# A change to a kernel

A Trainium2 kernel in raw Bass. Each change is traced through the code before it is run; then its result is given, and at the end why.

## The kernel

This version passes the check below. Parts that the changes do not touch are left out, as marked.

~~~python
from contextlib import ExitStack
import concourse.bass as bass
from concourse import mybir
ALU = mybir.AluOpType
ACT = mybir.ActivationFunctionType
F32 = mybir.dt.float32
BF16 = mybir.dt.bfloat16
I32 = mybir.dt.int32
AX = mybir.AxisListType.X
P = 128
CREDIT = 2
DEEP = 4
EPS = 1e-5
DROPPED = -1e30
def wait_all(eng, passed, *waits):
    for sem, value in waits:
        eng.wait_ge(sem, value)
    eng.sem_inc(passed, 1)
class Steps:
    def __init__(self, eng, sem, base, passed=None):
        self.eng, self.sem, self.base, self.n, self.passed = eng, sem, base, 0, passed
    def then(self, ins):
        ins.then_inc(self.sem, 1)
        self.n += 1
        if self.passed is not None:
            wait_all(self.eng, self.passed, (self.sem, self.base + self.n))
        else:
            self.eng.wait_ge(self.sem, self.base + self.n)
# ... lines 29 to 32 left out
        self.nc, self.t, self.B, self.S, self.D = nc, t, B, S, D
        self.T = S // P
        self.H = ctx.enter_context(nc.sbuf_tensor("H", [P, B, self.T, D], F32))
        self.kept_h = nc.dram_tensor("kept_h", [P, B, self.T, D], F32)
        self.ident = ctx.enter_context(nc.sbuf_tensor("ident", [P, P], F32))
        self.used = []
    def semaphore(self, ctx, name):
        sem = ctx.enter_context(self.nc.semaphore(name))
# ... lines 41 to 50 left out
    D = shape[-1]
    st.then(nc.vector.reduce_sum(total, x, axis=AX))
# ... lines 53 to 55 left out
    return nc.vector.reduce_sum(total, square, axis=AX)
def token_stage(net, X):
    nc, t, B, S, D, T = net.nc, net.t, net.B, net.S, net.D, net.T
# ... lines 59 to 65 left out
    with ExitStack() as ctx:
        def sb(name, shape, dt=F32):
            return ctx.enter_context(nc.sbuf_tensor(name, shape, dt))
        def sem(name):
            return net.semaphore(ctx, name)
# ... lines 71 to 87 left out
        rstd = sb("rstd", [P, NT])
        cen = sb("cen", SHAPE)
        sq = sb("sq", SHAPE)
        h = [sb(f"h{k}", SHAPE) for k in range(2)]
        z = [ctx.enter_context(nc.psum_tensor(f"z{k}", SHAPE, F32)) for k in range(2)]
        tab_ps = ctx.enter_context(nc.psum_tensor("tab_ps", [P, NK, D], F32))
        sum_ps = ctx.enter_context(nc.psum_tensor("sum_ps", [KW, 1], F32))
        loaded = sem("loaded")
        set_up = sem("set_up")
# ... lines 97 to 193 left out
            def normalise(p, k, turn, following=None):
                xr = X[:, bass.ds(p * 2, 2)].rearrange("p b t d -> p (b t) d")
                hr = h[k][:]
                st = Steps(dve, dve_step, p * STEPS, passed=dve_passed)
                dve.wait_ge(z_ready, p + 1)
                for n, (src, dst) in enumerate(((z[k][:], hr), (hr, xr), (xr, xr))):
                    centre_and_variance(nc, st, src, total[:], cen[:], sq[:], SHAPE).then_inc(var_ready, 1)
                    if following is not None and n < 2:
                        one_hot(*following, range(n * NK // 2, (n + 1) * NK // 2))
                    dve.wait_ge(rstd_ready, p * 3 + (n + 1))
                    if n == 0 and not (isinstance(turn, int) and turn == 0):
                        dve.wait_ge(h_kept[k], turn * 16)
                    st.then(nc.vector.tensor_tensor(dst, cen[:], rstd[:].unsqueeze(2).to_broadcast(SHAPE), ALU.mult))
                    if n == 2:
                        dve.sem_inc(x_scaled, 1)
                    if n == 0:
                        g, b = affine[:, n, :], affine[:, n + 1, :]
                        st.then(nc.vector.tensor_tensor(dst, dst, g.unsqueeze(1).to_broadcast(SHAPE), ALU.mult))
                        st.then(nc.vector.tensor_tensor(dst, dst, b.unsqueeze(1).to_broadcast(SHAPE), ALU.add))
                        dve.sem_inc(h_ready, 1)
                assert st.n == STEPS
# ... lines 215 to 226 left out
        def _(pe):
# ... lines 228 to 231 left out
            for tile in range(NK):
                last = nc.tensor.matmul(tab_ps[:, tile, :], emb[:, tile, :], weff[:, tile, :], start=True, stop=True)
            last.then_inc(tables_ready, 1)
            pe.wait_ge(table_split, 4)
            def project(p, k):
# ... lines 237 to 239 left out
                for m in range(NT):
                    for tile in range(NK):
                        for part in range(3):
                            last = nc.tensor.matmul(z[k][:, m, :], hot[k][:, tile, m * P:(m + 1) * P],
# ... lines 244 to 260 left out
RING = 8
# ... lines 262 to 264 left out
ON_POOL = (0, 4, 8, 12)
def states_in_order(NS):
    return [n for n in range(NS) if n not in ON_POOL] + list(ON_POOL)
def mamba_stage(net, X, layer):
    nc, t, B, S, D, T = net.nc, net.t, net.B, net.S, net.D, net.T
    NC, NS = t["m_A_log"].shape[2:4]
    R = t["m_dtproj_w"].shape[1]
# ... lines 272 to 276 left out
    BY_VECTOR = states_in_order(NS)[:NV]
    place = {n: j for j, n in enumerate(states_in_order(NS))}
    L = layer
    with ExitStack() as ctx:
        def sb(name, shape, dt=F32):
            return ctx.enter_context(nc.sbuf_tensor(f"m{L}_{name}", shape, dt))
        def sem(name):
            return net.semaphore(ctx, f"m{L}_{name}")
        def bank(name, *shape):
            return ctx.enter_context(nc.psum_tensor(f"m{L}_{name}", [P, *shape], F32))
# ... lines 287 to 302 left out
        sq = sb("sq", [P, T, D])
        ssq = sb("ssq", [P, T])
        rstd = sb("rstd", [P, T])
        xn = sb("xn", [P, T, 2, D])
        xT = sb("xT", [P, S + 3])
# ... lines 308 to 322 left out
        c_rows = [nc.dram_tensor(f"m{L}_c_rows{k}", [NP, S], F32) for k in range(2)]
# ... lines 324 to 330 left out
        Y = bank("Y", NC, S)
        dA = bank("dA", SLOTS, S)
        loaded, pads, w_step, weights_ready = sem("loaded"), sem("pads"), sem("w_step"), sem("weights_ready")
        decay_ready = sem("decay_ready")
        sq_ready, ssq_ready, var_eps, rstd_ready = sem("sq_ready"), sem("ssq_ready"), sem("var_eps"), sem("rstd_ready")
        xn_ready, xT_ps_ready, xT_ready = sem("xn_ready"), sem("xT_ps_ready"), sem("xT_ready")
# ... lines 337 to 350 left out
        def rows(eng, first, body):
            first()
            body(0, 0, False, True, True)
            with eng.Fori(0, B // 2 - 2) as i:
                for k in range(2):
                    body(i * 2 + (k + 1), 1 - k, True, True, True)
            body(B - 3, 1, True, True, True)
            body(B - 2, 0, True, True, False)
            body(B - 1, 1, True, False, False)
        LOADS = 12
        SCANS = NC * RING
        @block.sync
        def _(sp):
# ... lines 364 to 393 left out
            def first():
# ... lines 395 to 404 left out
        def _(pool):
# ... lines 406 to 446 left out
            def first():
# ... lines 448 to 469 left out
        def _(act):
# ... lines 471 to 482 left out
            def normalise(r):
                wait_all(act, act_passed, (rstd_ready, r + 1), (xT_ps_ready, r))
                for m in range(T):
                    last = nc.scalar.activation(xn[:, m], row(r)[:, m].unsqueeze(1).to_broadcast([P, 2, D]), ACT.Identity,
                                                scale=rstd[:, m:m + 1])
                last.then_inc(xn_ready, 1)
            def copy_xT(r):
                act.wait_ge(xT_ps_ready, r + 1)
                act.wait_ge(proj_ready, r * 4)
                nc.scalar.copy(xT[0:D, 2:S + 2], W1[0:D, :])
                nc.scalar.copy(xT[D:2 * D, 3:S + 3], W1[D:2 * D, :]).then_inc(xT_ready, 1)
            def stage(r, pieces):
                act.wait_ge(silu_done, r)
                for j in pieces:
                    act.wait_ge(proj_ready, r * 4 + (j + 1))
                    bias = conv_b[:, j:j + 1] if j < NC else 0.0
# ... lines 499 to 544 left out
            def first():
# ... lines 546 to 593 left out
        def _(dve):
# ... lines 595 to 660 left out
            def first():
# ... lines 662 to 691 left out
        def _(pe):
# ... lines 693 to 695 left out
            def transpose(r):
                pe.wait_ge(xn_ready, r + 1)
                pe.wait_ge(dt_ps_read, r * NC)
                for m in range(T):
                    last = nc.tensor.transpose(W1[:, m * P:(m + 1) * P], xn[:, m].rearrange("p a d -> p (a d)"), net.ident[:])
                last.then_inc(xT_ps_ready, 1)
            def project_u(r, c):
# ... lines 703 to 705 left out
                for pair in range(2):
                    last = nc.tensor.matmul((W0, W1)[c][:], w_u[:, pair, c * P:(c + 1) * P],
# ... lines 708 to 714 left out
            def project_ssm(r, k):
                pe.wait_ge(silu_done, r + 1)
                pe.wait_ge(staged, r * 4 + 4)
                for c in range(NC):
                    last = nc.tensor.matmul(W1[:], w_x[:, c, :], u[k][:, c, :], start=(c == 0), stop=(c == NC - 1))
# ... lines 720 to 741 left out
            def sum_state(r, n):
# ... lines 743 to 745 left out
                for c in range(NC):
                    last = nc.tensor.matmul(Y[:, c, :], net.ident[:], hC[place[n] % 2][:, c, :], start=(n == BY_VECTOR[0]),
                                            stop=False)
                last.then_inc(summed, 1)
            def sum_pool_state(r, n, c):
                j = ON_POOL.index(n)
                pe.wait_ge(pool_hc_ready, r * NP + (j + 1))
                last = nc.tensor.matmul(Y[:, c, :], net.ident[:], hC_pool[j % 2][:, c, :], start=False, stop=(n == ON_POOL[-1]))
                if c == NC - 1:
                    last.then_inc(pool_summed, 1)
            def output(r, more):
# ... lines 757 to 762 left out
                for m in range(T):
                    for c in range(NC):
                        last = nc.tensor.matmul(W0[:, m * D:(m + 1) * D], yg[:, c, m * P:(m + 1) * P], w_out[:, c, :],
                                                start=(c == 0), stop=(c == NC - 1))
                last.then_inc(out_ready, 1)
            def first():
# ... lines 769 to 811 left out
def mamba_end_stage(net, X):
    nc, t, B, S, D, T = net.nc, net.t, net.B, net.S, net.D, net.T
    G = 4 if B % 4 == 0 else 2
    GROUPS = B // G
    SHAPE = [P, G * T, D]
    with ExitStack() as ctx:
        def sb(name, shape, dt=F32):
            return ctx.enter_context(nc.sbuf_tensor(f"e_{name}", shape, dt))
        def sem(name):
            return net.semaphore(ctx, f"e_{name}")
# ... lines 822 to 824 left out
        total, rstd = sb("total", [P, G * T]), sb("rstd", [P, G * T])
        sq_x, sq = sb("sq_x", SHAPE), sb("sq", SHAPE)
        v, cen, w = sb("v", SHAPE), sb("cen", SHAPE), sb("w", SHAPE)
        kept = [sb(f"kept{k}", SHAPE) for k in range(2)]
        kept_loaded = [sem(f"kept_loaded{k}") for k in range(2)]
        loaded, set_up, dve_step, pool_step = sem("loaded"), sem("set_up"), sem("dve_step"), sem("pool_step")
# ... lines 831 to 835 left out
        def rows(tensor, i):
            return tensor[:, bass.ds(i * G, G)].rearrange("p b t d -> p (b t) d")
# ... lines 838 to 928 left out
def experts_stage(net, name, final_out):
    nc, t, B, S, D, T = net.nc, net.t, net.B, net.S, net.D, net.T
    E = t[f"{name}_gate"].shape[1]
# ... lines 932 to 935 left out
    RING = 4
    XC = 4
    EARLY = LEAD // PER
    PARTS = 3 * E
    F = D - 1
    final = final_out is not None
    with ExitStack() as ctx:
        def sb(n, shape, dt=F32):
            return ctx.enter_context(nc.sbuf_tensor(f"{name}_{n}", shape, dt))
        def sem(n):
            return net.semaphore(ctx, f"{name}_{n}")
        def bank(n, *shape):
            return ctx.enter_context(nc.psum_tensor(f"{name}_{n}", [P, *shape], F32))
# ... lines 949 to 959 left out
        both = sb("both", [P, D])
        half = sb("half", [P, T])
        total, rstd = sb("total", [P, T]), sb("rstd", [P, T])
        cen, sq = sb("cen", [P, T, D]), sb("sq", [P, T, D])
        xn = [sb(f"xn{k}", [P, T, 2, D]) for k in range(2)]
        x_kept = [sb(f"x_kept{k}", [P, T, D]) for k in range(2)]
        xT = [sb(f"xT{k}", [P, S]) for k in range(2)]
# ... lines 967 to 983 left out
        loaded, set_up, made = sem("loaded"), sem("set_up"), sem("made")
        ln_step, gate_step, out_step = sem("ln_step"), sem("gate_step"), sem("out_step")
        root_step, store_step = sem("root_step"), sem("store_step")
        var_ready, rstd_ready, xn_ready, x_kept_ready = sem("var_ready"), sem("rstd_ready"), sem("xn_ready"), sem("x_kept_ready")
        xT_ps_ready, xT_ready, gates_ready, gates_read = sem("xT_ps_ready"), sem("xT_ready"), sem("gates_ready"), sem("gates_read")
# ... lines 989 to 995 left out
        pool_passed, pe_passed, dve_passed = sem("pool_passed"), sem("pe_passed"), sem("dve_passed")
        block = ctx.enter_context(nc.Block())
        LOADS = 12 + 2 * final
        full, small = [P, T, D], [P, T, E]
# ... lines 1000 to 1003 left out
        def rows(eng, first, body):
            first()
            body(0, 0, False, True, True)
            with eng.Fori(0, B // 2 - 2) as i:
                for k in range(2):
                    body(i * 2 + (k + 1), 1 - k, True, True, True)
            body(B - 3, 1, True, True, True)
            body(B - 2, 0, True, True, False)
            body(B - 1, 1, True, False, False)
# ... lines 1013 to 1035 left out
        def _(pool):
# ... lines 1037 to 1048 left out
            def keep_x(r, k):
# ... lines 1050 to 1052 left out
                nc.gpsimd.tensor_copy(x_kept[k][:], xn[k][:, :, 0, :]).then_inc(x_kept_ready, 1)
            def store_row(r, k, turn):
# ... lines 1055 to 1058 left out
                if not (isinstance(turn, int) and turn == 0):
                    wait_all(pool, pool_passed, (stored[k], turn * 16))
# ... lines 1061 to 1065 left out
            def first():
# ... lines 1067 to 1090 left out
        def _(act):
            act.wait_ge(set_up, SET_UP)
            act.sem_inc(hid_ready, 2)
            def relu(r, i):
# ... lines 1095 to 1097 left out
                nc.scalar.activation(hid[i % RING][:], h_ps[i % 2][:], ACT.Relu).then_inc(hid_ready, 1)
            def copy_xT(r, k):
                act.wait_ge(xT_ps_ready, r + 1)
                if not (isinstance(r, int) and r < 2):
                    act.wait_ge(xc_ready, r * EP - EP)
                nc.scalar.copy(xT[k][0:F, :], front_ps[0:F, :])
                nc.scalar.copy(xT[k][D:D + F, :], front_ps[D:D + F, :]).then_inc(xT_ready, 1)
            def weigh(r):
                act.wait_ge(diff_ready, r + 1)
                nc.scalar.activation(prob[:, 0, :], prob[:, 0, :], ACT.Exp).then_inc(exp_ready, 1)
            def copy_combT(r, k):
# ... lines 1109 to 1112 left out
                nc.scalar.copy(combT16[k][0:PARTS, :], front_ps[0:PARTS, :]).then_inc(combT_ready, 1)
                nc.scalar.copy(combT[k][:], front_ps[0:PARTS, :]).then_inc(combT_ready, 1)
            def copy_yT(r):
                act.wait_ge(down_done, r * Q + (Q + RING))
                act.wait_ge(back_ready, r)
                nc.scalar.copy(yT[:], y_ps[:]).then_inc(yT_ready, 1)
            def first():
# ... lines 1120 to 1137 left out
        def _(dve):
            dve.wait_ge(loaded, 16 * LOADS)
            dve.wait_ge(set_up, SET_UP)
# ... lines 1141 to 1155 left out
            def centre(r):
                st = Steps(dve, ln_step, r * LN_STEPS, dve_passed)
                h = row_of_H(r)
                st.then(nc.vector.reduce_sum(total[:], h, axis=AX))
                st.then(nc.vector.scalar_tensor_tensor(cen[:], total[:].unsqueeze(2).to_broadcast(full), -1.0 / D, h,
                                                       ALU.mult, ALU.add))
            def variance(r):
                st = Steps(dve, ln_step, r * LN_STEPS + 2)
                st.then(nc.vector.tensor_tensor(sq[:], cen[:], cen[:], ALU.mult))
                nc.vector.reduce_sum(total[:], sq[:], axis=AX).then_inc(var_ready, 1)
            def normalise(r, k):
                dve.wait_ge(rstd_ready, r + 1)
                if not (isinstance(r, int) and r < 2):
                    dve.wait_ge(xT_ps_ready, r - 1)
                    if final:
                        dve.wait_ge(x_kept_ready, r - 1)
                shape = [P, T, 2, D]
                nc.vector.tensor_tensor(xn[k][:], cen[:].unsqueeze(2).to_broadcast(shape),
                                        rstd[:].unsqueeze(2).unsqueeze(3).to_broadcast(shape), ALU.mult).then_inc(xn_ready, 1)
# ... lines 1175 to 1181 left out
            def find_rest(r):
# ... lines 1183 to 1187 left out
                nc.vector.tensor_tensor(prob[:, 0, :], second, first_best, ALU.subtract).then_inc(diff_ready, 1)
# ... lines 1189 to 1203 left out
            def split(r):
# ... lines 1205 to 1208 left out
                st.then(nc.vector.tensor_tensor(parts[:, :, 2, :], comb[:], parts[:, :, 1, :], ALU.subtract))
                dve.sem_inc(parts_ready, 1)
            def scale_x(r, k, p):
                e = r * EP + p
                dve.wait_ge(c_ready, e + 1)
                if p == 0:
                    dve.wait_ge(xT_ready, r + 1)
                if not (isinstance(r, int) and r == 0 and p < XC):
                    dve.wait_ge(h_ready, (e - (XC - 1)) * PER)
                nc.vector.tensor_tensor(xc[p % XC][:], xT[k][:], c_ps[:], ALU.mult).then_inc(xc_ready, 1)
# ... lines 1219 to 1226 left out
            def centre_out(r):
                st = Steps(dve, out_step, r * OUT_STEPS)
                dve.wait_ge(back_taken, r + 1)
                dve.wait_ge(row_done, r)
                st.then(nc.vector.reduce_sum(total2[:], joined[:], axis=AX))
                st.then(nc.vector.scalar_tensor_tensor(cen2[:], total2[:].unsqueeze(2).to_broadcast(full), -1.0 / D, joined[:],
                                                       ALU.mult, ALU.add))
            def variance_out(r):
                st = Steps(dve, out_step, r * OUT_STEPS + 2)
                st.then(nc.vector.tensor_tensor(sq2[:], cen2[:], cen2[:], ALU.mult))
                nc.vector.reduce_sum(total2[:], sq2[:], axis=AX).then_inc(var2_ready, 1)
            def first():
                for r in range(2):
                    centre(r)
                    variance(r)
                    normalise(r, r)
                    dve.wait_ge(xn_ready, r + 1)
# ... lines 1244 to 1250 left out
            def body(r, k, back, more, norm):
                for i in range(Q):
# ... lines 1253 to 1262 left out
                    if norm and i == EXPERT_VECTOR["centre"]:
                        centre(r + 2)
                    if norm and i == EXPERT_VECTOR["variance"]:
                        variance(r + 2)
                    if norm and i == EXPERT_VECTOR["normalise"]:
                        normalise(r + 2, k)
# ... lines 1269 to 1277 left out
                    elif ahead % PER == 0 and more:
# ... lines 1279 to 1284 left out
            rows(dve, first, body)
        @block.tensor
        def _(pe):
            pe.wait_ge(loaded, 16 * LOADS)
            pe.wait_ge(set_up, SET_UP)
            pe.wait_ge(made, MADE)
            pe.sem_inc(down_done, RING)
            def turn_x(r, k):
                if isinstance(r, int) and r == 0:
                    wait_all(pe, pe_passed, (xn_ready, r + 1))
                else:
                    wait_all(pe, pe_passed, (combT_ready, r * 2), (xn_ready, r + 1))
                for m in range(T):
                    last = nc.tensor.transpose(front_ps[:, m * P:(m + 1) * P], xn[k][:, m].rearrange("p a d -> p (a d)"), net.ident[:])
                last.then_inc(xT_ps_ready, 1)
            def find_gates(r, k):
                if isinstance(r, int) and r == 0:
                    wait_all(pe, pe_passed, (xT_ready, r + 1))
                else:
                    wait_all(pe, pe_passed, (gates_read, r), (xT_ready, r + 1))
                    if not (isinstance(r, int) and r == 1):
                        wait_all(pe, pe_passed, (back_taken, r - 2))
                for m in range(T):
                    last = nc.tensor.matmul(back_ps[:, T * D + m * E:T * D + (m + 1) * E], xT[k][0:D, m * P:(m + 1) * P], w_gate[:],
                                            start=True, stop=True)
                last.then_inc(gates_ready, 1)
            def turn_weights(r):
                wait_all(pe, pe_passed, (xT_ready, r + 1), (parts_ready, r + 1))
                for m in range(T):
                    last = nc.tensor.matmul(front_ps[0:PARTS, m * P:(m + 1) * P], parts[:, m].rearrange("p a e -> p (a e)"),
                                            ident16[:], start=True, stop=True)
                last.then_inc(combT_ps_ready, 1)
# ... lines 1317 to 1322 left out
            def up(r, i):
# ... lines 1324 to 1328 left out
                for h in range(2):
                    last = nc.tensor.matmul(h_ps[i % 2][:, h, :], w1[h * D:(h + 1) * D, i, :], xc[p % XC][h * D:(h + 1) * D, :],
                                            start=True, stop=True)
                last.then_inc(h_ready, 1)
            def down(r, i):
# ... lines 1334 to 1337 left out
                for h in range(2):
                    last = nc.tensor.matmul(y_ps[h * D:(h + 1) * D, :], w2[:, i, h, :], hid[i % RING][:, h, :],
                                            start=(i == 0), stop=(i == Q - 1))
                last.then_inc(down_done, 1)
            def turn_y(r, k, rows_read):
                wait_all(pe, pe_passed, (back_taken, r), (gates_read, rows_read))
                wait_all(pe, pe_passed, (yT_ready, r + 1))
                for m in range(T):
                    y = back_ps[:, m * D:(m + 1) * D]
                    nc.tensor.matmul(y, yT[:, m * P:(m + 1) * P], both[:], start=True, stop=False)
                    last = nc.tensor.matmul(y, combT[k][:, m * P:(m + 1) * P], b2[:], start=False, stop=True)
                last.then_inc(back_ready, 1)
            def first():
                turn_x(0, 0)
# ... lines 1352 to 1355 left out
                turn_x(1, 1)
            def body(r, k, back, more, norm):
                for i in range(Q):
                    up(r, i)
                    if i % 2 == 1:
                        for j in (i - LAG - 1, i - LAG):
                            if j >= 0:
                                down(r, j)
                            elif back:
                                down(r - 1, j + Q)
                    if more and i == EXPERT_TENSOR["gates"]:
                        find_gates(r + 1, 1 - k)
                    if back and i == EXPERT_TENSOR["turn_y"]:
                        turn_y(r - 1, 1 - k, r + 2 if more else B)
                    if more and i == EXPERT_TENSOR["turn_weights"]:
                        turn_weights(r + 1)
                    ahead = i + LEAD
                    if ahead % PER == 0 and ahead < Q:
                        spread(r, k, ahead // PER)
                    elif ahead % PER == 0 and more:
                        spread(r + 1, 1 - k, (ahead - Q) // PER)
                    if norm and i == EXPERT_TENSOR["turn_x"]:
                        turn_x(r + 2, k)
                if not more:
                    for i in range(Q - LAG, Q):
                        down(r, i)
                    turn_y(r, k, B)
            rows(pe, first, body)
# ... lines 1384 to 1390 stand in the diff
        def sem(n):
# ... lines 1392 to 1447 stand in the diff
            nc.gpsimd.memset(xT[:], 1.0).then_inc(set_up, 1)
            for k in range(2):
                nc.gpsimd.memset(v[k][:], 1.0).then_inc(set_up, 1)
            pool.wait_ge(set_up, SET_UP)
            with pool.Fori(0, B) as r:
                wait_all(pool, pool_passed, (var_ready, r + 1))
                st = Steps(pool, pool_step, r)
                st.then(nc.gpsimd.tensor_scalar(rstd[:], total[:], 1.0 / D, EPS, ALU.mult, ALU.add))
                nc.gpsimd.tensor_tensor(rstd[:], rstd[:], half[:], ALU.pow).then_inc(rstd_ready, 1)
        @block.scalar
        def _(act):
# ... lines 1459 to 1505 stand in the diff
                st.then(nc.vector.reduce_sum(total[:], h, axis=AX))
                st.then(nc.vector.scalar_tensor_tensor(cen[:], total[:].unsqueeze(2).to_broadcast(full), -1.0 / D, h, ALU.mult, ALU.add))
            def variance(r):
                st = Steps(dve, ln_step, r * LN_STEPS + (LN_STEPS - 1))
                st.then(nc.vector.tensor_tensor(sq[:], cen[:], cen[:], ALU.mult))
                nc.vector.reduce_sum(total[:], sq[:], axis=AX).then_inc(var_ready, 1)
            def normalise(r):
# ... lines 1513 to 1523 stand in the diff
                nc.vector.tensor_tensor(o[:], ops[:, :, 0:D], factor[:].unsqueeze(2).to_broadcast(full), ALU.mult).then_inc(o_taken, 1)
                st.then(nc.vector.tensor_tensor(row_of_H(r), row_of_H(r), bo[:].unsqueeze(1).to_broadcast(full), ALU.add))
# ... lines 1526 to 1633 stand in the diff
        net = Net(nc, ctx, t, B, S, D)
        token_stage(net, net.H)
        net.clear_semaphores()
        for layer in range(2):
            mamba_stage(net, net.H, layer)
            net.clear_semaphores()
        mamba_end_stage(net, net.H)
        net.clear_semaphores()
        experts_stage(net, "f0", None)
        net.clear_semaphores()
        attention_stage(net)
        net.clear_semaphores()
        experts_stage(net, "f1", out)
        net.clear_semaphores()
def lay_out(i):
    import numpy as np
    def c(*a, axis=0):
        return np.concatenate([np.asarray(x) for x in a], axis)
    a = {k: np.asarray(v) for k, v in i.items()}
    t = {"ident": np.eye(P, dtype=np.float32)}
    for name, k in (("id_event", "x"), ("id_fault", "itok_BS_0_255"), ("id_syscall", "itok_BS_0_511"),
                    ("id_opcode", "itok_BS_0_127"), ("id_transition", "itok_BS_0_63"), ("id_result", "itok_BS_0_3")):
        t[name] = a[k]
    W = a["L0_tok_W"]
    D = W.shape[0]
    tables = [("et", 0, 0, 0), ("fc", 0, 16, 64), ("sc", 1, 0, 0), ("of", 2, 0, 0), ("tt", 3, 0, 0), ("rc", 3, 16, 64)]
    E = np.zeros((33, 4, P), np.float32)
    Wt = np.zeros((32, 4, D), np.float32)
    ids = np.full((P, 4), -1, np.float32)
    for n, (name, tile, row, col) in enumerate(tables):
# ... lines 1664 to 1679 left out
    R, NS = a["L0_attn_dtproj_w"].shape[2], a["L0_attn_A_log"].shape[2]
    bc = xp[:, R:]
    c_rows = bc[:, NS:][:, states_in_order(NS)]
    c_rows = c(c_rows, np.zeros_like(c_rows), axis=1)
    rows = c(c_rows, c_rows, c_rows, xp[:, :R], bc[:, :NS], axis=1).transpose(0, 2, 1)
    t |= {"m_in_w": c(inw, inw, axis=1), "m_norm_w": c(a["L0_attn_norm_w"], a["L0_attn_norm_w"], axis=1)[:, :, None],
          "m_conv_w": a["L0_attn_conv_w"][:, :, 0, :].transpose(0, 2, 1), "m_conv_b": channels(a["L0_attn_conv_b"]),
          "m_xproj_w": channels(rows), "m_dtproj_w": a["L0_attn_dtproj_w"].transpose(0, 2, 1),
          "m_dtproj_b": channels(a["L0_attn_dtproj_b"]), "m_A_log": channels(a["L0_attn_A_log"]),
          "m_D": channels(a["L0_attn_D_param"]), "m_out_w": channels(a["L0_attn_outproj_w"].transpose(0, 2, 1))}
    def experts(name, w1, b1, w2, b2, gate, gate_b):
        E, H, D = w1.shape
# ... lines 1692 to 1705 left out
    wq, wk, bq, bk = a["L1_attn_Wq"], a["L1_attn_Wk"], a["L1_attn_bq"], a["L1_attn_bk"]
    t |= {"a_wq": c(wq.T, bq[None]), "a_wk": c(wk.T, bk[None]), "a_wv": c(a["L1_attn_Wv"], a["L1_attn_bv"][:, None], axis=1),
          "a_wo": a["L1_attn_Wo"].T, "a_bo": a["L1_attn_bo"],
          "a_first": c(c(wq[0:1].T, bq[None, 0:1]), c(wk[0:1].T, bk[None, 0:1]), axis=1)}
    return {k: np.ascontiguousarray(v) for k, v in t.items()}
def kernel(**inputs):
# ... lines 1712 to 1717 left out
    B, S = inputs["x"].shape
    D = inputs["L0_tok_W"].shape[0]
# ... lines 1720 to 1722 left out
~~~

## The check

Each version is built for the chip and then run in the instruction-level simulator with its race detector on. The run must end, and the outputs must be finite and agree with the reference within bounds. A version can fail by a data race, a semaphore race, a deadlock, NaN or inf, wrong values, a read of memory that it has not written, or a refusal by the build. The simulator fills memory that was never written with NaN and refuses most reads of bytes that still belong to an earlier tile. The race detector takes semaphore waits and drains, with what follows from them, as order. Queue order serves between TensorE's matmuls and transposes, except in the row-tile case below; on another engine it does not order a compute instruction's write after an earlier compute instruction's read, whatever the distance. It also counts as data races, when nothing orders them, two engines on one PSUM bank and 32-partition quadrant, reads included; two matmuls from different row tiles of one tiling mode into one bank and quadrant; and two Pool instructions in which different Q7 cores both read or both write the same 16 partitions, the cores being counted from each operand's start partition. A wait on an engine's compute instruction covers its earlier compute instructions. Most reads of SBUF or PSUM bytes last written under another tensor's name are refused, padding included.

## Change 1, to the kernel above

~~~diff
--- before.py
+++ after.py
@@ -1384,7 +1384,8 @@
 def attention_stage(net):
     nc, t, B, S, D, T = net.nc, net.t, net.B, net.S, net.D, net.T
     SCALE = float(D) ** -0.5
-    RING = 4
+    F = D - 1
+    HALVES = T // 2
     with ExitStack() as ctx:
         def sb(n, shape, dt=F32):
             return ctx.enter_context(nc.sbuf_tensor(f"a_{n}", shape, dt))
@@ -1392,56 +1393,74 @@
             return net.semaphore(ctx, f"a_{n}")
         def bank(n):
             return ctx.enter_context(nc.psum_tensor(f"a_{n}", [P, S], F32))
-        wq = sb("wq", [D + 1, D])
-        wk = sb("wk", [D + 1, D])
-        wv = sb("wv", [D, D + 1])
+        wq, wq_last = sb("wq", [D, 2, D]), sb("wq_last", [F, D])
+        wk, wk_last = sb("wk", [P, 2, D]), sb("wk_last", [P, D])
+        wv, wv2 = sb("wv", [D, D + 1]), sb("wv2", [D, 2, D])
         wo = sb("wo", [D, D])
-        wvo = sb("wvo", [D + 1, D + 2])
+        wvo = sb("wvo", [P, D + 2])
+        first_last = sb("first_last", [P, 2])
         bo = sb("bo", [P, D])
         half = sb("half", [P, T])
         total, rstd = sb("total", [P, T]), sb("rstd", [P, T])
-        cen, sq, xn = sb("cen", [P, T, D]), sb("sq", [P, T, D]), sb("xn", [P, T, D])
-        xT = sb("xT", [D + 1, S])
-        qT = [sb(f"qT{k}", [D, S]) for k in range(2)]
-        kT = [sb(f"kT{k}", [D, S]) for k in range(2)]
+        cen, sq, xn = sb("cen", [P, T, D]), sb("sq", [P, T, D]), sb("xn", [P, T, 2, D])
+        xT = sb("xT", [P, S])
+        qT = [sb(f"qT{k}", [P, S]) for k in range(2)]
+        kT = [sb(f"kT{k}", [P, S]) for k in range(2)]
         v = [sb(f"v{k}", [P, T, D + 1]) for k in range(2)]
         mask = [sb(f"mask{k}", [P, T, 2]) for k in range(2)]
         mx, bias = sb("mx", [P, T]), sb("bias", [P, T])
-        p = [sb(f"p{k}", [P, S]) for k in range(RING)]
-        pT = [sb(f"pT{k}", [P, T, P]) for k in range(2)]
+        p = [sb(f"p{m}", [P, S]) for m in range(T)]
+        pT = [sb(f"pT{m}", [P, T, P]) for m in range(T)]
         factor = sb("factor", [P, T])
         o = sb("o", [P, T, D])
         s_ps = [bank(f"s_ps{k}") for k in range(2)]
         pT_ps = [bank(f"pT_ps{k}") for k in range(2)]
         o_ps = [bank(f"o_ps{k}") for k in range(2)]
         xk_ps, qv_ps = bank("xk_ps"), bank("qv_ps")
-        loaded, set_up, wvo_ps_ready, wvo_ready = sem("loaded"), sem("set_up"), sem("wvo_ps_ready"), sem("wvo_ready")
+        loaded, set_up, folded = sem("loaded"), sem("set_up"), sem("folded")
+        wvo_ps_ready, wvo_ready = sem("wvo_ps_ready"), sem("wvo_ready")
         ln_step, pool_step, end_step = sem("ln_step"), sem("pool_step"), sem("end_step")
         var_ready, rstd_ready, xn_ready = sem("var_ready"), sem("rstd_ready"), sem("xn_ready")
         xT_ps_ready, xT_ready = sem("xT_ps_ready"), sem("xT_ready")
-        q_ps_ready, q_ready, k_ps_ready, k_ready = sem("q_ps_ready"), sem("q_ready"), sem("k_ps_ready"), sem("k_ready")
+        qk_ps_ready, q_ready, k_ready = sem("qk_ps_ready"), sem("q_ready"), sem("k_ready")
         v_ps_ready, v_ready, mask_ready = sem("v_ps_ready"), sem("v_ready"), sem("mask_ready")
         s_ready, mx_ready, bias_ready, p_ready = sem("s_ready"), sem("mx_ready"), sem("bias_ready"), sem("p_ready")
         pT_ps_ready, pT_ready, o_ready, o_taken = sem("pT_ps_ready"), sem("pT_ready"), sem("o_ready"), sem("o_taken")
         pool_passed, pe_passed = sem("pool_passed"), sem("pe_passed")
         block = ctx.enter_context(nc.Block())
-        LOADS = 6
+        LOADS = 14
         SET_UP = 4
+        FOLDED = 6
         LN_STEPS = 3
         END_STEPS = 5
-        full = [P, T, D]
+        full, twice = [P, T, D], [P, T, 2, D]
         def row_of_H(r):
             return net.H[:, bass.ds(r, 1)].rearrange("p a t d -> p (a t) d")
         def v_of(ps):
             return ps[:, 0:T * (D + 2)].rearrange("p (t d) -> p t d", t=T)
+        def rows(eng, one_row):
+            one_row(0, 0, 0)
+            one_row(1, 1, 1)
+            with eng.Fori(1, B // 2 - 1) as i:
+                for k in range(2):
+                    one_row(i * 2 + k, k)
+            one_row(B - 2, 0, B - 2)
+            one_row(B - 1, 1, B - 1)
         @block.sync
         def _(sp):
-            sp.dma_start(wq[:], t["a_wq"]).then_inc(loaded, 16)
-            sp.dma_start(wk[:], t["a_wk"]).then_inc(loaded, 16)
             sp.dma_start(wv[:], t["a_wv"]).then_inc(loaded, 16)
             sp.dma_start(wo[:], t["a_wo"]).then_inc(loaded, 16)
+            sp.dma_start(wq[0:F, 0], t["a_wq"][0:F]).then_inc(loaded, 16)
+            sp.dma_start(wq[F:D, 0], t["a_wq"][D:D + 1]).then_inc(loaded, 16)
+            sp.dma_start(wq_last[:], t["a_wq"][F].partition_broadcast(F)).then_inc(loaded, 16)
+            sp.dma_start(wk[D:D + F, 0], t["a_wk"][0:F]).then_inc(loaded, 16)
+            sp.dma_start(wk[D + F:2 * D, 0], t["a_wk"][D:D + 1]).then_inc(loaded, 16)
+            sp.dma_start(wk_last[D:D + F], t["a_wk"][F].partition_broadcast(F)).then_inc(loaded, 16)
+            for h in range(2):
+                sp.dma_start(wvo[h * D:h * D + F, D:D + 2], t["a_first"][0:F]).then_inc(loaded, 16)
+                sp.dma_start(wvo[h * D + F:h * D + D, D:D + 2], t["a_first"][D:D + 1]).then_inc(loaded, 16)
+            sp.dma_start(first_last[:], t["a_first"][F].partition_broadcast(P)).then_inc(loaded, 16)
             sp.dma_start(bo[:], t["a_bo"].partition_broadcast(P)).then_inc(loaded, 16)
-            sp.dma_start(wvo[:, D:D + 2], t["a_first"]).then_inc(loaded, 16)
         @block.gpsimd
         def _(pool):
             nc.gpsimd.memset(half[:], -0.5).then_inc(set_up, 1)
@@ -1459,47 +1478,63 @@
             act.wait_ge(set_up, SET_UP)
             act.wait_ge(loaded, 16 * LOADS)
             act.wait_ge(wvo_ps_ready, 1)
-            nc.scalar.copy(wvo[:, 0:D], qv_ps[0:D + 1, 0:D]).then_inc(wvo_ready, 1)
-            def front(r, k, m):
-                if m == 1:
-                    act.wait_ge(xT_ps_ready, r + 1)
-                    nc.scalar.copy(xT[0:D, :], xk_ps[0:D, :]).then_inc(xT_ready, 1)
-                if m == 2:
-                    act.wait_ge(q_ps_ready, r + 1)
-                    nc.scalar.copy(qT[k][:], qv_ps[0:D, :]).then_inc(q_ready, 1)
-                if m == 3:
-                    act.wait_ge(k_ps_ready, r + 1)
-                    nc.scalar.copy(kT[k][:], xk_ps[0:D, :]).then_inc(k_ready, 1)
-                    act.wait_ge(v_ps_ready, r + 1)
-                    nc.scalar.copy(v[k][:, :, 0:D], v_of(qv_ps)[:, :, 0:D]).then_inc(v_ready, 1)
-            def turned(r, m):
-                act.wait_ge(pT_ps_ready, r * T + (m + 1))
-                nc.scalar.copy(pT[m % 2][:], pT_ps[m % 2][:].rearrange("p (t q) -> p t q", t=T)).then_inc(pT_ready, 1)
+            nc.scalar.copy(wvo[:, 0:D], qv_ps[:, 0:D]).then_inc(wvo_ready, 1)
+            def copy_xT(r):
+                act.wait_ge(xT_ps_ready, r + 1)
+                for h in range(2):
+                    last = nc.scalar.copy(xT[h * D:h * D + F, :], xk_ps[h * D:h * D + F, :])
+                last.then_inc(xT_ready, 1)
+            def copy_qk(r, k):
+                act.wait_ge(qk_ps_ready, r + 1)
+                nc.scalar.copy(qT[k][:], qv_ps[:]).then_inc(q_ready, 1)
+                nc.scalar.copy(kT[k][:], xk_ps[:]).then_inc(k_ready, 1)
+            def copy_v(r, k):
+                act.wait_ge(v_ps_ready, r + 1)
+                nc.scalar.copy(v[k][:, :, 0:D], v_of(qv_ps)[:, :, 0:D]).then_inc(v_ready, 1)
+            def turned(h, i):
+                act.wait_ge(pT_ps_ready, h + 1)
+                for j in range(2):
+                    last = nc.scalar.copy(pT[2 * i + j][:], pT_ps[j][:].rearrange("p (t q) -> p t q", t=T))
+                last.then_inc(pT_ready, 1)
+            def exponents(h, i):
+                for j in range(2):
+                    m = 2 * i + j
+                    act.wait_ge(bias_ready, h * 2 + (j + 1))
+                    last = nc.scalar.activation(p[m][:], s_ps[j][:], ACT.Exp, bias=bias[:, m:m + 1], scale=SCALE)
+                last.then_inc(p_ready, 1)
             def one_row(r, k, number=None):
-                for m in range(T):
-                    if m >= 2:
-                        turned(r, m - 2)
-                    elif number != 0:
-                        turned(r - 1, m - 2 + T)
-                    act.wait_ge(bias_ready, r * T + (m + 1))
-                    nc.scalar.activation(p[m][:], s_ps[m % 2][:], ACT.Exp, bias=bias[:, m:m + 1], scale=SCALE).then_inc(p_ready, 1)
-                    if number != B - 1:
-                        front(r + 1, 1 - k, m)
-            for m in range(T):
-                front(0, 0, m)
-            one_row(0, 0, 0)
-            one_row(1, 1, 1)
-            with act.Fori(1, B // 2 - 1) as i:
-                for k in range(2):
-                    one_row(i * 2 + k, k)
-            one_row(B - 2, 0, B - 2)
-            one_row(B - 1, 1, B - 1)
-            for m in (T - 2, T - 1):
-                turned(B - 1, m)
+                h = r * HALVES
+                if number != 0:
+                    turned(h - 1, 1)
+                exponents(h, 0)
+                if number != B - 1:
+                    copy_xT(r + 1)
+                    copy_qk(r + 1, 1 - k)
+                turned(h, 0)
+                exponents(h + 1, 1)
+                if number != B - 1:
+                    copy_v(r + 1, 1 - k)
+            copy_xT(0)
+            copy_qk(0, 0)
+            copy_v(0, 0)
+            rows(act, one_row)
+            turned(B * HALVES - 1, 1)
         @block.vector
         def _(dve):
             dve.wait_ge(loaded, 16 * LOADS)
             dve.wait_ge(set_up, SET_UP)
+            st = Steps(dve, folded, 0)
+            st.then(nc.vector.tensor_tensor(wv2[:, :, 0:F], wv[:, 0:F].unsqueeze(1).to_broadcast([D, 2, F]),
+                                            wv[:, F:D].unsqueeze(1).to_broadcast([D, 2, F]), ALU.subtract))
+            st.then(nc.vector.tensor_copy(wv2[:, :, F:D], wv[:, D:D + 1].unsqueeze(1).to_broadcast([D, 2, 1])))
+            st.then(nc.vector.tensor_tensor(wq[0:F, 0], wq[0:F, 0], wq_last[:], ALU.subtract))
+            st.then(nc.vector.tensor_copy(wq[:, 1], wq[:, 0]))
+            st.then(nc.vector.tensor_tensor(wk[D:D + F, 0], wk[D:D + F, 0], wk_last[D:D + F], ALU.subtract))
+            st.then(nc.vector.tensor_copy(wk[D:P, 1], wk[D:P, 0]))
+            for h in range(2):
+                rows_h = wvo[h * D:h * D + F, D:D + 2]
+                st.then(nc.vector.tensor_tensor(rows_h, rows_h, first_last[h * D:h * D + F], ALU.subtract))
+            assert st.n == FOLDED + 2
             def centre(r):
                 st = Steps(dve, ln_step, r * LN_STEPS)
                 h = row_of_H(r)
@@ -1513,11 +1548,27 @@
                 dve.wait_ge(rstd_ready, r + 1)
                 if not (isinstance(r, int) and r == 0):
                     dve.wait_ge(xT_ps_ready, r)
-                nc.vector.tensor_tensor(xn[:], cen[:], rstd[:].unsqueeze(2).to_broadcast(full), ALU.mult).then_inc(xn_ready, 1)
+                nc.vector.tensor_tensor(xn[:], cen[:].unsqueeze(2).to_broadcast(twice),
+                                        rstd[:].unsqueeze(2).unsqueeze(3).to_broadcast(twice), ALU.mult).then_inc(xn_ready, 1)
+            def biases(h, i):
+                for j in range(2):
+                    m = 2 * i + j
+                    if j == 0:
+                        dve.wait_ge(s_ready, h + 1)
+                    nc.vector.reduce_max(mx[:, m:m + 1], s_ps[j][:], axis=AX).then_inc(mx_ready, 1)
+                for j in range(2):
+                    m = 2 * i + j
+                    dve.wait_ge(mx_ready, h * 2 + (j + 1))
+                    nc.vector.tensor_scalar(bias[:, m:m + 1], mx[:, m:m + 1], -SCALE, None, ALU.mult).then_inc(bias_ready, 1)
+            def find_mask(r, k):
+                dve.wait_ge(v_ps_ready, r + 1)
+                dve.wait_ge(v_ready, r + 1)
+                nc.vector.tensor_scalar(mask[k][:], v_of(qv_ps)[:, :, D:D + 2], 0.0, None, ALU.not_equal).then_inc(mask_ready, 1)
             def finish(r, k):
                 st = Steps(dve, end_step, r * END_STEPS)
                 ops = v_of(o_ps[k])
                 dve.wait_ge(o_ready, r + 1)
+                dve.wait_ge(mask_ready, r + 1)
                 st.then(nc.vector.reciprocal(factor[:], ops[:, :, D]))
                 st.then(nc.vector.tensor_tensor(factor[:], factor[:], mask[k][:, :, 0], ALU.mult))
                 st.then(nc.vector.tensor_tensor(factor[:], factor[:], mask[k][:, :, 1], ALU.mult))
@@ -1526,108 +1577,107 @@
                 dve.wait_ge(o_taken, r + 1)
                 st.then(nc.vector.tensor_tensor(row_of_H(r), row_of_H(r), o[:], ALU.add))
             def one_row(r, k, number=None):
-                for m in range(T):
-                    dve.wait_ge(s_ready, r * T + (m + 1))
-                    nc.vector.reduce_max(mx[:, m:m + 1], s_ps[m % 2][:], axis=AX).then_inc(mx_ready, 1)
-                    dve.wait_ge(mx_ready, r * T + (m + 1))
-                    nc.vector.tensor_scalar(bias[:, m:m + 1], mx[:, m:m + 1], -SCALE, None, ALU.mult).then_inc(bias_ready, 1)
-                    if m == 0:
-                        dve.wait_ge(v_ready, r + 1)
-                        nc.vector.tensor_scalar(mask[k][:], v_of(qv_ps)[:, :, D:D + 2], 0.0, None, ALU.not_equal).then_inc(mask_ready, 1)
-                        if number != B - 1:
-                            normalise(r + 1)
-                    more = number not in (B - 2, B - 1)
-                    if m == 1 and more:
-                        centre(r + 2)
-                    if m == 2 and more:
-                        variance(r + 2)
-                    if m == 3 and number != 0:
-                        dve.wait_ge(mask_ready, r)
-                        finish(r - 1, 1 - k)
-            centre(0)
-            variance(0)
-            normalise(0)
-            dve.wait_ge(xn_ready, 1)
-            centre(1)
-            variance(1)
-            one_row(0, 0, 0)
-            one_row(1, 1, 1)
-            with dve.Fori(1, B // 2 - 1) as i:
-                for k in range(2):
-                    one_row(i * 2 + k, k)
-            one_row(B - 2, 0, B - 2)
-            one_row(B - 1, 1, B - 1)
-            dve.wait_ge(mask_ready, B)
-            finish(B - 1, 1)
+                h = r * HALVES
+                more = number not in (B - 2, B - 1)
+                biases(h, 0)
+                if number not in (0, 1):
+                    finish(r - 2, k)
+                find_mask(r, k)
+                if more:
+                    centre(r + 2)
+                    variance(r + 2)
+                biases(h + 1, 1)
+                if more:
+                    normalise(r + 2)
+            for r in range(2):
+                centre(r)
+                variance(r)
+                normalise(r)
+                dve.wait_ge(xn_ready, r + 1)
+            rows(dve, one_row)
+            for r in (B - 2, B - 1):
+                finish(r, r % 2)
         @block.tensor
         def _(pe):
             pe.wait_ge(loaded, 16 * LOADS)
             pe.wait_ge(set_up, SET_UP)
-            nc.tensor.matmul(qv_ps[0:D + 1, 0:D], wv[:], wo[:], start=True, stop=True).then_inc(wvo_ps_ready, 1)
+            pe.wait_ge(folded, 2)
+            nc.tensor.matmul(qv_ps[:, 0:D], wv2[:].rearrange("p a d -> p (a d)"), wo[:], start=True, stop=True).then_inc(wvo_ps_ready, 1)
             pe.wait_ge(wvo_ready, 1)
-            pe.sem_inc(p_ready, CREDIT)
-            def front(r, k, m):
-                first = isinstance(r, int) and r == 0
-                if m == 1:
-                    wait_all(pe, pe_passed, (xn_ready, r + 1))
+            pe.wait_ge(folded, FOLDED + 2)
+            pe.sem_inc(p_ready, 1)
+            pe.sem_inc(pT_ready, 1)
+            def turn_x(r):
+                wait_all(pe, pe_passed, (xn_ready, r + 1))
+                if not (isinstance(r, int) and r == 0):
+                    wait_all(pe, pe_passed, (k_ready, r))
+                for c in range(T):
+                    last = nc.tensor.transpose(xk_ps[:, c * P:(c + 1) * P], xn[:, c].rearrange("p a d -> p (a d)"), net.ident[:])
+                last.then_inc(xT_ps_ready, 1)
+            def project_qk(r):
+                wait_all(pe, pe_passed, (xT_ready, r + 1))
+                if not (isinstance(r, int) and r == 0):
+                    wait_all(pe, pe_passed, (v_ready, r), (mask_ready, r))
+                nc.tensor.matmul(qv_ps[:], wq[:].rearrange("p a d -> p (a d)"), xT[0:D, :], start=True, stop=True)
+                nc.tensor.matmul(xk_ps[:], wk[D:P].rearrange("p a d -> p (a d)"), xT[D:P, :], start=True, stop=True).then_inc(qk_ps_ready, 1)
+            def project_v(r):
+                wait_all(pe, pe_passed, (q_ready, r + 1))
+                for c in range(T):
+                    h = c % 2 * D
+                    last = nc.tensor.matmul(v_of(qv_ps)[:, c, :], xT[h:h + D, c * P:(c + 1) * P], wvo[h:h + D], start=True, stop=True)
+                last.then_inc(v_ps_ready, 1)
+            def scores(h, k, i):
+                wait_all(pe, pe_passed, (p_ready, h + 1))
+                for j in range(2):
+                    m = 2 * i + j
+                    last = nc.tensor.matmul(s_ps[j][:], qT[k][j * D:(j + 1) * D, m * P:(m + 1) * P], kT[k][j * D:(j + 1) * D, :],
+                                            start=True, stop=True)
+                last.then_inc(s_ready, 1)
+            def turn(h, i):
+                wait_all(pe, pe_passed, (p_ready, h + 2), (pT_ready, h + 1))
+                for j in range(2):
                     for c in range(T):
-                        last = nc.tensor.transpose(xk_ps[0:D, c * P:(c + 1) * P], xn[:, c, :], net.ident[:])
-                    last.then_inc(xT_ps_ready, 1)
-                if m == 2:
-                    if first:
-                        wait_all(pe, pe_passed, (xT_ready, r + 1))
-                    else:
-                        wait_all(pe, pe_passed, (xT_ready, r + 1), (mask_ready, r))
-                    nc.tensor.matmul(qv_ps[0:D, :], wq[:], xT[:], start=True, stop=True).then_inc(q_ps_ready, 1)
-                    nc.tensor.matmul(xk_ps[0:D, :], wk[:], xT[:], start=True, stop=True).then_inc(k_ps_ready, 1)
-                if m == 3:
-                    wait_all(pe, pe_passed, (q_ready, r + 1))
+                        last = nc.tensor.transpose(pT_ps[j][:, c * P:(c + 1) * P], p[2 * i + j][:, c * P:(c + 1) * P], net.ident[:])
+                last.then_inc(pT_ps_ready, 1)
+            def values(r, k, i, first):
+                wait_all(pe, pe_passed, (pT_ready, r * HALVES + (i + 2)))
+                if i == 0:
+                    wait_all(pe, pe_passed, (v_ready, r + 1))
+                    if not first:
+                        wait_all(pe, pe_passed, (o_taken, r - 1))
+                for m in range(2 * i, 2 * i + 2):
                     for c in range(T):
-                        last = nc.tensor.matmul(v_of(qv_ps)[:, c, :], xT[:, c * P:(c + 1) * P], wvo[:], start=True, stop=True)
-                    last.then_inc(v_ps_ready, 1)
-            def turn(m):
-                for c in range(T):
-                    last = nc.tensor.transpose(pT_ps[m % 2][:, c * P:(c + 1) * P], p[m][:, c * P:(c + 1) * P], net.ident[:])
-                last.then_inc(pT_ps_ready, 1)
-            def values(r, k, m, first):
-                wait_all(pe, pe_passed, (pT_ready, r * T + (m + 1)))
-                if m == 0:
-                    if first:
-                        wait_all(pe, pe_passed, (v_ready, r + 1))
-                    else:
-                        wait_all(pe, pe_passed, (v_ready, r + 1), (o_taken, r - 1))
-                for c in range(T):
-                    last = nc.tensor.matmul(v_of(o_ps[k])[:, m, 0:D + 1], pT[m % 2][:, c, :], v[k][:, c, :],
-                                            start=(c == 0), stop=(c == T - 1))
-                if m == T - 1:
+                        last = nc.tensor.matmul(v_of(o_ps[k])[:, m, 0:D + 1], pT[m][:, c, :], v[k][:, c, :],
+                                                start=(c == 0), stop=(c == T - 1))
+                if i == 1:
                     last.then_inc(o_ready, 1)
             def one_row(r, k, number=None):
+                h = r * HALVES
+                more = number != B - 1
                 wait_all(pe, pe_passed, (q_ready, r + 1), (k_ready, r + 1))
-                for m in range(T):
-                    wait_all(pe, pe_passed, (p_ready, r * T + (m + 1)))
-                    nc.tensor.matmul(s_ps[m % 2][:], qT[k][:, m * P:(m + 1) * P], kT[k][:], start=True, stop=True).then_inc(s_ready, 1)
-                    if m >= 2 or number != 0:
-                        turn((m - 2) % T)
-                    if m >= 3:
-                        values(r, k, m - 3, number in (0, 1))
-                    elif number != 0:
-                        values(r - 1, 1 - k, m - 3 + T, False)
-                    if number != B - 1:
-                        front(r + 1, 1 - k, m)
-            for m in range(T):
-                front(0, 0, m)
-            one_row(0, 0, 0)
-            one_row(1, 1, 1)
-            with pe.Fori(1, B // 2 - 1) as i:
-                for k in range(2):
-                    one_row(i * 2 + k, k)
-            one_row(B - 2, 0, B - 2)
-            one_row(B - 1, 1, B - 1)
-            for m in range(3):
-                if m < 2:
-                    pe.wait_ge(p_ready, B * T + (m + 1))
-                    turn(m - 2 + T)
-                values(B - 1, 1, m - 3 + T, False)
+                scores(h, k, 0)
+                if number != 0:
+                    turn(h - 1, 1)
+                if more:
+                    turn_x(r + 1)
+                if number != 0:
+                    values(r - 1, 1 - k, 0, number in (1, 2))
+                if more:
+                    project_qk(r + 1)
+                scores(h + 1, k, 1)
+                turn(h, 0)
+                if number != 0:
+                    values(r - 1, 1 - k, 1, False)
+                if more:
+                    project_v(r + 1)
+            turn_x(0)
+            project_qk(0)
+            project_v(0)
+            rows(pe, one_row)
+            last_row = B - 1
+            turn(B * HALVES - 1, 1)
+            for i in range(2):
+                values(last_row, 1, i, False)
 def tower(nc, t, out):
     B, S, D = out.shape
     with ExitStack() as ctx:
~~~

### Trace

1. The diff, in order, all in `attention_stage`.
 - Header: `RING` goes; `F = D - 1` and `HALVES = T // 2` come.
 - Weights: `wq`, `wk`, `wv2` and `wvo` take two-half layouts; `wv2`, `wq_last`, `wk_last` and `first_last` are new.
 - Work tiles: `xn` becomes [P, T, 2, D]; `xT`, `qT` and `kT` take 128 partitions; `pT` grows from 2 to 4 tiles.
 - Semaphores: `folded` and `qk_ps_ready` are new. `LOADS` = 14, `FOLDED` = 6.
 - sync: 14 loads.
 - Activation: `copy_xT`, `copy_qk`, `copy_v`, `turned` and `exponents` work on pairs of banks.
 - Vector: folding steps, `biases`, `find_mask`, `finish` two rows late, `normalise` two rows ahead.
 - Tensor: `turn_x`, `project_qk`, `project_v`, `scores`, `turn`, `values`, with credits of 1 on `p_ready` and `pT_ready`.

2. Sizes. The printed loops used m = 0..3, so T = 4 and S = 512. The slices `wk[D:P]` beside `[P, 2, D]` tiles and `xT[D:P]` against `wk[D:P]` give D = 64, F = 63. PSUM: s_ps 2, pT_ps 2, o_ps 2, xk_ps, qv_ps make 8 banks of 2 KiB, which is all of them. SBUF growth is mainly two `pT` tiles (4 KiB) and `xn` (1 KiB) plus small weights; the stage's own tiles are around 40 KiB beside H, whose B is not printed. No total can be formed.

3. Loads: wv, wo (2), wq (2), wq_last (1), wk (2), wk_last (1), wvo four, first_last, bo. That is 2+2+1+2+1+4+1+1 = 14, equal to `LOADS`. Are all rows of `wvo[:, D:D+2]` filled? Rows 0:63, 63:64, 64:127 and 127:128, yes. `wk` rows 0:64 stay unwritten, but every read is `wk[D:P]`. The memset puts 1.0 in `xT` rows 63 and 127, and `copy_xT` leaves those rows alone.

4. Folding. `Steps(dve, folded, 0)` makes 2 + 2 + 2 + 2 = 8 increments, which matches `FOLDED + 2`. PE waits 2 before it reads `wv2` and 8 before any projection. Activation writes `wvo[:, 0:D]` while Vector may write columns D:D+2; the bytes are disjoint. Two-input Vector operands start together at partition 0 or at 64, so no quadrant mismatch arises. Arithmetic: a centred row sums to zero, so x63 = -(sum of the others); subtracting row 63 from the rest and placing the bias in row 63 is exact.

5. `project_qk(0)`: the first matmul uses partitions 0:64 into `qv_ps`, the second 64:128 into `xk_ps`. These are two row tiles in two banks. The earlier writes there, the fold matmul and the transposes, have been read: `wvo_ready` and `xT_ready` stand between. Later rows also wait `(v_ready, r), (mask_ready, r)`. No conflict.

6. `scores(h, k, i)`: j = 0 takes rows 0:64 into `s_ps[0]`, j = 1 takes rows 64:128 into `s_ps[1]`. Separate banks again. The guard `p_ready >= h + 1`, with one credit, means the exponents of half h-1 are done.

7. `project_v(0)` is the next pair of row tiles. Its lines are `h = c % 2 * D` and `nc.tensor.matmul(v_of(qv_ps)[:, c, :], xT[h:h + D, ...], wvo[h:h + D], start=True, stop=True)`. By hand:
 - c = 0: partitions 0:64, output `qv_ps` columns 0:66, all 128 partitions.
 - c = 1: partitions 64:128, output columns 66:132, all 128 partitions.
 - c = 2: 0:64, columns 132:198.
 - c = 3: 64:128, columns 198:264.
 `v_of` covers 264 fp32 columns, 1056 bytes, so all four stay inside one bank. Does anything order c = 0 before c = 1? The only wait, `(q_ready, r + 1)`, precedes the loop, and the only increment on a matmul follows it. The Trainium skill's page "PSUM — Partial Sum Buffer" says that different row tiles may not access one bank at the same time, that software must keep them apart, and that two such writes of one tiling mode into one bank and quadrant raise the collision error. Disjoint columns do not help, since the rule goes by bank and quadrant. Queue order does not serve across row tiles of one tiling mode in one bank and quadrant. Nothing closes this: c = 0 and c = 1 conflict in all four quadrants. The removed code used `xT[:, ...]` with 65 rows from partition 0 for each c, so it had only one row tile.

8. Remaining PE work: `turn_x`, `turn` and `values` contract over 128 partitions, so they use one full tile. Their bank reuse waits on `k_ready`, `pT_ready` and `o_taken`.

9. `biases` and `exponents`: the exponent with j = 0 waits `bias_ready >= 2h + 1`, after the maximum over `s_ps[0]`. The maximum over `s_ps[1]` may still run, in the other bank. The exponent with j = 1 waits 2h + 2, after that maximum. `mx` is rewritten one row later through bias_ready, p_ready and s_ready, so its earlier read is ordered.

10. `find_mask(r)` waits `v_ready >= r + 1`, hence after Activation has left `qv_ps`. The next write there waits `mask_ready`. `finish(r - 2, k)` ends its `mask[k]` reads with waited steps before `find_mask` rewrites the tile.

11. Deadlock, first trips: Vector `normalise(1)` waits `xT_ps_ready >= 1`, from `turn_x(0)`, which needs only `xn_ready >= 1`. PE row 0: `scores(0)` meets the credit 1; `turn_x(1)` needs `xn_ready >= 2` and `k_ready >= 1`, both supplied before the loop. `project_qk(1)` waits `mask_ready >= 1`, which `find_mask(0)` gives after `biases(0)`. `turn(0, 0)` waits `p_ready >= 2` and the `pT_ready` credit. Middle row r: `values(r - 1, ..., 1)` waits `pT_ready >= 2r + 1`, supplied by `turned(2r - 1, 1)` at the start of Activation's row r; `finish(r - 2)` needs `o_ready >= r - 1`, posted in PE row r - 1. Last: `turn(2B - 1, 1)` waits `p_ready >= 2B + 1`, equal to 2B exponent pairs plus the credit. No cycle.

12. `pT` reuse: `turned(h, 0)` waits for `turn(h, 0)`, issued after `values(r - 1, ..., 0)`, the last reader of pT[0] and pT[1]. `turned(h - 1, 1)` of a later row likewise follows the transposes issued after `values(..., 1)`. Ordered.

13. Weighing. The one fault is step 7, present on every schedule and met before the first attention row: alternating 64-row tiles write one PSUM bank and the same quadrants with no wait between. The values might come out right in simulation, but the race detector counts this pair. Forecast: a data race on `qv_ps` in `project_v(0)`.

Verdict before the run: it fails with a data race (chance of passing: 4 in 100).

### Result

The version failed with a data race.

~~~text
PsumBankConflict: PSUM bank conflict (core 0): PE WRITE(a_qv_ps) and the earlier PE WRITE(a_qv_ps) both use PSUM bank 7, partitions 0-31, and nothing orders them: the earlier instruction is PE instruction #7693 and engine PE is only synchronized with PE instructions through #7692. PSUM collision: two Tensor Engine matmuls from different row tiles (stationary operands at SBUF partitions 0 and 64, tiling mode 64x128) write the same PSUM bank quadrant (partitions 0-127 and 0-127) without ordering. The PE array runs different row tiles of one tiling mode concurrently; on trn2 this is NRT error 1004 (PSUM_COLLISION) at 4 or more fp32 columns per matmul and silently wrong sums at 1-2 columns.
Prior Instruction I-12593 :  PE Matmult out=[dt.float32@a_qv_ps_set:[[512, 128], [1, 66]]] in=[dt.float32@a_wvo_set:[[66, 64], [1, 66]], dt.float32@a_xT_set:[[512, 64], [1, 128]]] start_tensor_calc=True stop_tensor_calc=True tile_size=(64, 128) tile_position=(0, 0) 
Current Instruction I-12594 :  PE Matmult out=[dt.float32@a_qv_ps_set+66:[[512, 128], [1, 66]]] in=[dt.float32@a_wvo_set+4224:[[66, 64], [1, 66]], dt.float32@a_xT_set+32896:[[512, 64], [1, 128]]] start_tensor_calc=True stop_tensor_calc=True tile_size=(64, 128) tile_position=(64, 0) 
~~~

## Trying a fix

Step 7 found this fault. Instructions I-12593 and I-12594 are its c = 0 and c = 1 of `project_v(0)`: tile positions (0, 0) and (64, 0), outputs 66 columns apart in bank 7. A repair needs one row tile for that bank; both halves hold equal operands, so rows 0:64 serve every c.

~~~diff
--- before.py
+++ after.py
@@ -1624,6 +1624,5 @@
                 wait_all(pe, pe_passed, (q_ready, r + 1))
                 for c in range(T):
-                    h = c % 2 * D
-                    last = nc.tensor.matmul(v_of(qv_ps)[:, c, :], xT[h:h + D, c * P:(c + 1) * P], wvo[h:h + D], start=True, stop=True)
+                    last = nc.tensor.matmul(v_of(qv_ps)[:, c, :], xT[0:D, c * P:(c + 1) * P], wvo[0:D], start=True, stop=True)
                 last.then_inc(v_ps_ready, 1)
             def scores(h, k, i):
~~~

All four projections now start at SBUF partition 0, as does the `wq` matmul into `qv_ps`, so queue order serves there. `project_qk` and `scores` keep their two row tiles in separate banks. No count, wait or space total changes; the second half of `wvo` is merely unread by the matmuls. The remaining risk is a fault hidden in the later, unexecuted rows, such as the paired `mx_ready` and `bias_ready` increments; their printed waits look sufficient. Chance of passing: 85 in 100.

The patched version passed the check.

The run confirms that one row tile in `project_v` removes the conflict, and that no second fault appears in this check; the patched version was not run on a chip. The patch cures the fault and adds no wait. One row tile was not strictly needed, as the proposal said: a semaphore wait between matmuls of different row tiles would also have ordered them. It gives up the alternation of row tiles there, so the second copies in `wv2` and `wvo`, with their loads and folding, now serve nothing. `project_qk` and `scores` need no mending.

## Why change 1 failed

The deciding rule is in the message and in the Trainium skill's page "PSUM — Partial Sum Buffer": unordered writes from different row tiles of one tiling mode may not share a bank and quadrant. Before the change, every value projection started at partition 0, so queue order was enough. A run on a chip would be spoiled: that page reports error 1004 at 4 or more columns, and these matmuls have 66.

The trace in hindsight. Step 7 decided it, and the message names exactly its pair. The recounts hold: 14 loads, 8 folding steps, 264 columns or 1056 bytes, and 2B + 1 for the last `p_ready` wait. Step 1 is wrong in one detail: it says that the five Activation helpers work on pairs of banks, but `copy_xT` reads only `xk_ps` and `copy_v` reads only `qv_ps`. Step 9 is wrong, without harm, where it says that the maximum over `s_ps[1]` may still run during the exponent with j = 0: `biases` issues both `reduce_max` instructions before either `tensor_scalar`, so a wait on the first `bias_ready` increment covers both maxima. The word "exact" in step 4 holds in algebra; in fp32 a centred row sums to zero only up to rounding. Steps 5 and 6, which cleared `project_qk` and `scores` because each row tile has its own bank, are borne out by the patched version, which keeps those matmuls. Its pass also supports the folding, deadlock and `pT` checks of steps 4, 11 and 12. Step 2 left the SBUF total open because B is not printed; the failing version built and ran, so space was no obstacle.

To carry over. When a contraction is split into row tiles, such as halves at SBUF partitions 0 and 64, list the PSUM bank and quadrants that each one writes; two row tiles of one tiling mode that write the same bank and quadrant need a wait or an explicit drain between them, even where their columns are disjoint.
